# A change to a kernel

A Trainium2 kernel in raw Bass. Each change is traced through the code before it is run; then its result is given, and at the end why.

## The inputs

From the reference program:

~~~python
kernel_name = 'mk_adj_preln_d4_adj_r2_cc2d4e'
~~~

The reference program's inputs, by name, type and shape:

~~~text
x: float32 [8, 1024, 128]
adj: float32 [8, 1024, 1024]
L0_gnn_eps: float32 [1]
L0_gnn_W1: float32 [128, 256]
L0_gnn_b1: float32 [256]
L0_gnn_W2: float32 [256, 128]
L0_gnn_b2: float32 [128]
L1_gnn_W: float32 [128, 128]
L1_gnn_b: float32 [128]
L2_gnn_W_q: float32 [128, 128]
L2_gnn_W_k: float32 [128, 128]
L2_gnn_W_v: float32 [128, 128]
L2_gnn_W_e: float32 [8, 1]
L2_gnn_W_o: float32 [128, 128]
L3_gnn_W: float32 [4, 128, 128]
L3_gnn_w1: float32 [4, 128]
L3_gnn_b1: float32 [4]
L3_gnn_w2: float32 [4, 128]
L3_gnn_b2: float32 [4]
L3_gnn_alpha: float32 [4]
L3_gnn_bias: float32 [4, 128]
~~~

## The kernel

This version passes the check below. Parts that the changes do not touch are left out, as marked.

~~~python
from contextlib import ExitStack
import numpy as np
import concourse.bass as bass
from concourse import mybir
F32 = mybir.dt.float32
BF16 = mybir.dt.bfloat16
I32 = mybir.dt.int32
ALU = mybir.AluOpType
ACT = mybir.ActivationFunctionType
AX = mybir.AxisListType
P = 128
MASKED = -1.0e30
# ... lines 13 to 16 left out
def graph_layers(nc, x_in, adj, eps0, W1, b1, W2, b2, Wg, bg, Wq, Wk, Wv, We, Wo,
                 W3, w31, b31, w32, b32, alpha, bias3, out, scratch, shifts):
    NB, N, D = x_in.shape
    T = N // P
    C1 = W1.shape[1] // P
    H = We.shape[0]
    HD = D // H
    H3 = W3.shape[0]
    HALF = 512
    NH = N // HALF
    PARTS = 3
    KS = 6 * HD
    RING = 8
    SCALE = float(HD) ** -0.5
    assert D == P and C1 * P == W1.shape[1] and NH == 2 and (T * H + T + T * H3) % RING == 0 and H == 8 and T == 8
    HT = T // 2
    TILES = T * H + T + T * H3
    uses, count = {}, [0] * 4
    def use(unit, *key):
        uses[key] = (unit, count[unit])
        count[unit] += 1
    for t in range(T):
        use(0, "adjT", t)
    use(0, "agg", 0)
    use(1, "hid", 0)
    use(0, "hid", 1)
    use(1, "mlp", 0)
    use(0, "mlp", 1)
    use(1, "agg", 1)
    use(0, "lin1", 0)
    use(1, "lin1", 1)
    use(2, "hT", 2)
# ... lines 49 to 60 stand in the diff
        for h in range(H):
            use(h % 2, "score", j, h)
    for g in range(2):
        use(g, "oN", g)
    use(2, "oT")
    use(3, "wo", 0)
    use(0, "wo", 1)
    use(1, "hT", 3)
    use(2, "f2")
    use(3, "amax")
    use(0, "f1", 0)
    use(1, "f1", 1)
    use(2, "ca")
    for t in range(T):
        use(t % 2, "fts", t)
    for h in range(H3):
        use(h % 2, "num", h)
        use(2, "den", h)
        if h:
            use(3, "denT", h - 1)
        if h + 2 < H3:
            use(3, "f1", h + 2)
    use(3, "denT", H3 - 1)
    for t in range(T):
        use(2 + t % 2, "tail", t)
    with ExitStack() as ctx:
        def sb(name, shape, dt=F32):
            return ctx.enter_context(nc.sbuf_tensor(name, shape, dt))
        def sem(name):
# ... lines 90 to 95 stand in the diff
        b1c = sb("b1c", [P, C1])
        b2r = sb("b2r", [P, P])
        bgr = sb("bgr", [P, P])
        wT = sb("wT", [P, 5, P])
        w3 = sb("w3", [P, H3, P])
        b3r = sb("b3r", [P, H3, P])
        u12 = sb("u12", [P, 2, H3])
        u1rep = sb("u1rep", [P, H3, P])
        col = sb("col", [P, 64])
        epsc, wec, b31c, b32c, alc = col[:, 0:1], col[:, 1:1 + H], col[:, 10:10 + H3], col[:, 14:14 + H3], col[:, 18:18 + H3]
        oneE, one, wabs, wpos, oma, mhalf = col[:, 22:23], col[:, 23:24], col[:, 24:24 + H], col[:, 32:32 + H], col[:, 40:40 + H3], col[:, 48:48 + T]
        wneg = col[:, 56:56 + H]
# ... lines 108 to 113 stand in the diff
        m0 = sb("m0", [P, N])
        stacks = sb("stacks", [P, 2 * H * N], BF16)
        qs = stacks[:, 0:H * N].rearrange("p (h n) -> p h n", h=H)
        ks = stacks[:, H * N:].rearrange("p (h n) -> p h n", h=H)
        s32 = stacks[:, :].bitcast(F32)
        vals = s32[:, 0:T * H3 * P].rearrange("p (t h d) -> p t h d", t=T, h=H3)
        numT = s32[:, T * H3 * P:].rearrange("p (h n) -> p h n", h=H3)
# ... lines 121 to 126 stand in the diff
        misc = sb("misc", [P, 3 * N])
        parts = misc[:, :].bitcast(BF16).rearrange("p (s k n) -> p s k n", s=2, k=PARTS)
        rho = misc[:, 0:2 * N].rearrange("p (h n) -> p h n", h=2)
        tail = misc[:, :].rearrange("p (k c) -> p k c", c=HALF)
        va = sb("va", [P, T, H, 32])
        denS = va[:, :, :, :].rearrange("p t h c -> p (t h c)").rearrange("p (h n) -> p h n", h=H3)
        xin = sb("xin", [P, T, P])
        x = sb("x", [P, T, P])
        hN = sb("hN", [P, T, P])
        hT = sb("hT", [P, N])
        tmpT = sb("tmpT", [P, N])
        caT = sb("caT", [P, N])
        drep = m0[:, :].rearrange("p (t h c) -> p t h c", t=T, h=H3)
# ... lines 140 to 142 left out
        amax, namax, asum, esum, ve, rstd, nm, deg, dinv, dpos, degc, re = [stat[:, i, :] for i in range(12)]
        mx = sb("mx", [P, H, T])
        mneg = sb("mneg", [P, H, T])
        mrow = sb("mrow", [4 * T, 2, P], BF16)
# ... lines 147 to 157 left out
        setup_pool = sem("setup_pool")
        setup_dve = sem("setup_dve")
        setup_pe = sem("setup_pe")
        adj_in = [sem(f"adj_in{i}") for i in range(T)]
# ... lines 162 to 167 stand in the diff
        x_stored = sem("x_stored")
        x_final = sem("x_final")
        full = [sem(f"full{i}") for i in range(4)]
# ... lines 171 to 177 left out
        mneg_ready = sem("mneg_ready")
# ... lines 179 to 181 left out
        h_ready = sem("h_ready")
        deg_ok = sem("deg_ok")
        parts_own = sem("parts_own")
        parts_ready = sem("parts_ready")
# ... lines 186 to 191 stand in the diff
        m0_ready = sem("m0_ready")
        pm_ready = sem("pm_ready")
        pm_used = sem("pm_used")
# ... lines 195 to 211 left out
        def wait_full(eng, b, *key):
            u, n = uses[key]
            eng.wait_ge(full[u], b * count[u] + n + 1)
            return U[u]
        def wait_free(b, *key):
            u, n = uses[key]
            nc.tensor.wait_ge(free[u], b * count[u] + n + 1)
            return U[u]
# ... lines 220 to 225 stand in the diff
            return ins.then_inc(free[uses[key][0]], 1)
        def filled(ins, *key):
            return ins.then_inc(full[uses[key][0]], 1)
# ... lines 229 to 233 left out
        def graphs(eng, prologue, main, between, epilogue):
            prologue()
            with eng.Fori(0, NB - 1) as b:
                main(b, True)
                between(b)
            main(NB - 1, False)
            epilogue(NB - 1)
        BETWEEN = [("agg", 0), ("tail", 0), ("agg", 1), ("agg", 2), ("tail", 1), ("agg", 3), ("tail", 2), ("agg", 4), ("agg", 5),
                   ("tail", 3), ("agg", 6), ("tail", 4), ("agg", 7), ("agg out", 0), ("tail", 5), ("hid", 0), ("tail", 6),
                   ("mlp", 0), ("tail", 7)]
        @block.sync
        def _(sp):
# ... lines 246 to 250 left out
            def load_adj(b):
                for t in range(T):
                    sp.dma_start(adjN[:, t, :], adj_v[bass.ds(b, 1), t].rearrange("a p m -> (a p) m")).then_inc(adj_in[t], 16)
            def load_x(b):
                sp.dma_start(xin[:, :, :], x_v[bass.ds(b, 1)].rearrange("a p t d -> (a p) t d")).then_inc(x_loaded, 16)
# ... lines 256 to 275 left out
            def main(b, more):
                wait_read(sp, b, "q")
                apart(sp)
                wait_read(sp, b, "k")
                for h in range(H):
                    for s, dst in enumerate((qs, ks)):
                        sp.dma_start(dst[0:HD, h, :], parts[h * HD:(h + 1) * HD, s, 0, :]).then_inc(stacked0[h], 16)
                for s in range(2):
                    sp.wait_ge(parts_ready, b * 2 + s + 1)
                    sp.dma_start(scratch[s].rearrange("k r n -> r k n"), parts[:, s, :, :]).then_inc(parts_out, 16)
                sp.wait_ge(parts_out, b * 32 + 32)
                for s, dst in ((0, qs), (1, ks)):
                    src = scratch[s].rearrange("k (h d) n -> k d h n", h=H)
                    order = (0, 0, 0, 1, 1, 2) if s == 0 else (0, 1, 2, 0, 1, 0)
                    for i, k in enumerate(order):
                        if i:
                            sp.dma_start(dst[i * HD:(i + 1) * HD, :, :], src[k]).then_inc(stacked, 16)
                for c in range(2):
                    wait_read(sp, b, "maxT", c)
                    sp.dma_start(shifts[c * 4 * N:(c + 1) * 4 * N].rearrange("(k p) -> k p", p=P), mrow[:, c, :]).then_inc(shift_out, 16)
                    sp.wait_ge(shift_out, b * 32 + 16 * c + 16)
# ... lines 297 to 303 stand in the diff
                    sp.wait_ge(x_taken, b + 1)
                    apart(sp)
                    load_x(b + 1)
            def store(b):
                sp.wait_ge(x_final, b * T + T)
                apart(sp)
                sp.dma_start(out_v[bass.ds(b, 1)].rearrange("a p t d -> (a p) t d"), hb[:, :, 0:P]).then_inc(x_stored, 16)
            graphs(sp, lambda: None, main, store, store)
            sp.wait_ge(x_stored, NB * 16)
        @block.gpsimd
        def _(pool):
            nc.gpsimd.memset(ident[:, :], 0.0).then_inc(setup_pool, 1)
# ... lines 316 to 318 left out
            nc.gpsimd.affine_select(out=ident[:, :], in_=ident[:, :], compare_op=ALU.not_equal, fill=1.0,
# ... lines 320 to 322 left out
            def norm(b, k):
                for half in range(2):
                    c = slice(half * HT, half * HT + HT)
                    pool.wait_ge(ln_var, b * 8 + 2 * k + half + 1)
                    nc.gpsimd.tensor_tensor(rstd[:, c], ve[:, c], mhalf[:, c], ALU.pow).then_inc(ln_rstd, 1)
            def stats(b):
# ... lines 329 to 337 stand in the diff
                for s, (name, src) in enumerate((("q", tmpT), ("k", m0))):
                    wait_read(pool, b, name)
                    nc.gpsimd.tensor_tensor(src[:, :], src[:, :], parts[:, s, 0, :], ALU.subtract).then_inc(parts_own, 1)
                    pool.wait_ge(parts_own, b * 4 + 2 * s + 1)
                    apart(pool)
                    nc.gpsimd.tensor_copy(parts[:, s, 1, :], src[:, :]).then_inc(parts_own, 1)
                    pool.wait_ge(parts_own, b * 4 + 2 * s + 2)
                    nc.gpsimd.tensor_tensor(parts[:, s, 2, :], src[:, :], parts[:, s, 1, :], ALU.subtract).then_inc(parts_ready, 1)
                pool.wait_ge(parts_ready, b * 2 + 2)
                apart(pool)
# ... lines 348 to 353 stand in the diff
                    s = (j % 2) * 2 * N
                    nc.gpsimd.tensor_tensor(pm[:, s:s + N], m0[:, :], adjT[:, j, :], ALU.add)
                    nc.gpsimd.tensor_tensor(pm[:, s + N:s + 2 * N], m0[:, :], adjT[:, j, :], ALU.subtract).then_inc(pm_ready, 1)
                norm(b, 3)
                pool.wait_ge(f2_part, b + 1)
                apart(pool)
                nc.gpsimd.partition_all_reduce(f2x, f2p, P, bass.bass_isa.ReduceOp.max).then_inc(f2_max, 1)
                pool.wait_ge(h_ready, b * 4 * T + 4 * T)
                pool.wait_ge(pm_used, b * T + T)
                for t in range(T):
                    nc.gpsimd.tensor_tensor(hb[:, t, :].rearrange("p (h d) -> p h d", h=H3), b3r[:, :, :],
                                            hN[:, t, :].unsqueeze(1).to_broadcast([P, H3, P]), ALU.add).then_inc(hb_ready, 1)
                if more:
                    stats(b + 1)
            def elu_sums(b, t):
                o = 3 * (t % 2)
                pool.wait_ge(elu_ready, b * T + t + 1)
                nc.gpsimd.tensor_tensor(tail[:, o, :], tail[:, o + 1, :], tail[:, o + 2, :], ALU.add).then_inc(elu_part, 1)
                pool.wait_ge(elu_part, b * 2 * T + 2 * t + 1)
                nc.gpsimd.tensor_tensor(tail[:, o, 0:2 * P], tail[:, o, 0:2 * P], tail[:, o, 2 * P:4 * P], ALU.add).then_inc(elu_part, 1)
                pool.wait_ge(elu_part, b * 2 * T + 2 * t + 2)
                nc.gpsimd.tensor_tensor(tail[:, o, 0:P], tail[:, o, 0:P], tail[:, o, P:2 * P], ALU.add).then_inc(elu_sum, 1)
# ... lines 376 to 388 stand in the diff
            act.wait_ge(setup_pe, 1)
            nc.scalar.activation(wT[:, :, :].rearrange("p k o -> p (k o)"), U[0][:, 0:5 * P], ACT.Copy).then_inc(setup_pe, 1)
            def normalise(b, k, src):
                for t in range(T):
                    if t % HT == 0:
                        act.wait_ge(ln_coef, b * 8 + 2 * k + t // HT + 1)
                    nc.scalar.activation(hN[:, t, :], src[:, t, :], ACT.Relu, bias=nm[:, t:t + 1],
                                         scale=rstd[:, t:t + 1]).then_inc(h_ready, 1)
            def sums(b, t):
                act.wait_ge(adj_max, b * T + t + 1)
                nc.scalar.activation(tmpT[:, :], adjN[:, t, :], ACT.Copy, accum_out=asum[:, t:t + 1]).then_inc(plain_sum, 1)
                act.wait_ge(plain_sum, b * T + t + 1)
                nc.scalar.activation(tmpT[:, :], adjN[:, t, :], ACT.Exp, bias=namax[:, t:t + 1],
                                     accum_out=esum[:, t:t + 1]).then_inc(adj_sum, 1)
                act.wait_ge(adj_sum, b * T + t + 1)
            def adj_turned(b, m, before=None):
                if before is not None:
                    act.wait_ge(mixed, before * T * H3 + (H3 - 1) * T + m + 1)
                to_sbuf(b, adjT[:, m, :], "adjT", m)
            def to_sbuf(b, dst, *key):
                u = wait_full(act, b, *key)
                freed(nc.scalar.activation(dst, u[:, :], ACT.Copy), *key)
            def hidden(b):
# ... lines 412 to 426 stand in the diff
                normalise(b, 2, x)
                to_sbuf(b, hT[:, :], "hT", 2)
                u = wait_full(act, b, "q")
                nc.scalar.activation(parts[:, 0, 0, :], u[:, :], ACT.Copy, scale=SCALE)
                freed(nc.scalar.activation(tmpT[:, :], u[:, :], ACT.Copy, scale=SCALE), "q")
# ... lines 432 to 440 stand in the diff
                for g, dst in ((0, tmpT), (1, hT)):
                    to_sbuf(b, dst[:, :], "pv", g)
                to_sbuf(b, hT[:, :], "oT")
                normalise(b, 3, x)
                to_sbuf(b, hT[:, :], "hT", 3)
# ... lines 446 to 450 left out
                for j in range(T):
                    if j == T - 1:
                        wait_read(act, b, "amax")
# ... lines 454 to 456 left out
                    act.wait_ge(tile_used, b * TILES + n - RING + 1)
                    nc.scalar.activation(ring[:, n % RING, :], adjT[:, j, :], ACT.Exp).then_inc(weights, 1)
                    act.wait_ge(weights, b * (T * H + T) + n + 1)
                    nc.scalar.activation(adjT[:, j, :], adjT[:, j, :], ACT.Exp, scale=PENALTY).then_inc(k_ready, 1)
                to_sbuf(b, caT[:, :], "ca")
                for h in range(H3):
# ... lines 463 to 465 left out
                    to_sbuf(b, numT[:, h, :], "num", h)
# ... lines 467 to 469 left out
                    freed(nc.scalar.activation(denS[:, h, :], u[:, 0:HALF], ACT.Copy), "den", h)
                    if h + 2 < H3:
                        exp_rho(b, h + 2)
                    if more and h < 2:
                        for t in range(h * HT, h * HT + HT):
                            sums(b + 1, t)
                    if more and h == 2:
                        normalise(b + 1, 0, xin)
# ... lines 478 to 488 left out
            def between(b):
                for what, t in BETWEEN:
                    if what == "tail":
                        elus(b, t)
                    elif what == "agg out":
# ... lines 494 to 500 stand in the diff
                normalise(0, 0, xin)
                for t in range(T):
# ... lines 503 to 509 stand in the diff
            for i in range(4):
                pe.sem_inc(free[i], 1)
            pe.wait_ge(setup_pool, 4)
            pe.wait_ge(w_in, 16 * N_W)
            for i in range(5):
                last = pe.transpose(U[0][:, i * P:(i + 1) * P], wnat[:, i, :], ident[:, :])
# ... lines 516 to 519 left out
            def half(ap, i):
                return ap[:, i * HALF:(i + 1) * HALF]
            def halves(u, lhsT, rhs):
                for i in range(NH):
                    last = pe.matmul(half(u, i), lhsT, half(rhs, i), start=True, stop=True)
                return last
            def aggregate(b, i, m, diag):
                u = wait_free(b, "agg", i) if m == 0 else U[uses["agg", i][0]]
                pe.wait_ge(h_ready, b * 4 * T + i * T + m + 1)
                for k in range(NH):
                    pe.matmul(half(u, k), hN[:, m, :], half(adjT[:, m, :], k), start=(m == 0), stop=False, skip_group_check=True)
                last = pe.matmul(u[:, m * P:(m + 1) * P], hN[:, m, :], diag, start=False, stop=(m == T - 1), skip_group_check=True)
                if m == T - 1:
                    filled(last, "agg", i)
            def node_rows(b, lhs, weights_T, *key):
                for k in range(2):
                    u = wait_free(b, *key, k)
                    for t in range(HT):
                        n = k * HT + t
                        last = pe.matmul(u[:, t * P:(t + 1) * P], lhs[:, n * P:(n + 1) * P], weights_T, start=True, stop=True)
                    filled(last, *key, k)
            def features_up(b, k, *key):
                u = wait_free(b, *key)
                for t in range(T):
                    pe.wait_ge(h_ready, b * 4 * T + k * T + t + 1)
# ... lines 545 to 548 left out
            def turn_adj(b, m):
                u = wait_free(b, "adjT", m)
# ... lines 551 to 562 left out
            def mlp_out(b):
                for c in range(C1):
                    made(b, "hid", c)
                for k in range(2):
                    u = wait_free(b, "mlp", k)
                    for t in range(HT):
                        n = k * HT + t
                        for c in range(C1):
                            last = pe.matmul(u[:, t * P:(t + 1) * P], hid[:, c, n * P:(n + 1) * P], w2[:, c, :], start=(c == 0), stop=(c == C1 - 1))
                    filled(last, "mlp", k)
            def attend(b, j, g, k):
# ... lines 574 to 576 left out
                for h4 in range(4):
                    h = 4 * g + h4
                    last = pe.matmul(pv[32 * h4:32 * h4 + 32, k * HALF:(k + 1) * HALF], va[:, j, h, :],
                                     half(ring[:, (j * H + h) % RING, :], k),
# ... lines 581 to 583 left out
            def sum_columns(b, h, j):
                d = wait_free(b, "den", h) if j == 1 else U[uses["den", h][0]]
                n = T * H + T + h * T + j
                for par in range(2):
                    for k in range(NH):
                        c = 32 * (par * NH + k)
                        last = pe.matmul(d[c:c + 32, 0:HALF], drep[:, j - 1 + par, h, :], half(ring[:, (n - 1 + par) % RING, :], k),
                                         start=(j == 1), stop=(j == T - 1), tile_position=(0, c), skip_group_check=True)
                last.then_inc(tile_used, 2)
            def turn_sums(b, h):
                u = wait_free(b, "denT", h)
                made(b, "den", h)
                for c in range(HALF // P):
                    last = pe.matmul(u[:, c * 4:c * 4 + 4], denS[:, h, c * P:(c + 1) * P], ident[:, 0:P:32], start=True, stop=True)
                filled(last, "denT", h)
            def f1_rows(b, h):
                u = wait_free(b, "f1", h)
                filled(halves(u, u1rep[:, h, :], hT), "f1", h)
            def main(b, more):
                for m in range(T):
                    aggregate(b, 1, m, ident[:, :])
                made(b, "agg", 1)
                node_rows(b, tmpT, wT[:, 0, :], "lin1")
                features_up(b, 2, "hT", 2)
                made(b, "hT", 2)
                u = wait_free(b, "q")
                filled(halves(u, wT[:, 1, :], hT), "q")
                u = wait_free(b, "k")
                filled(halves(u, wT[:, 2, :], hT), "k")
                u = wait_free(b, "v")
                for t in range(T):
                    last = pe.matmul(u[:, t * P:(t + 1) * P], hT[:, t * P:(t + 1) * P], wT[:, 3, :], start=True, stop=True)
# ... lines 616 to 625 stand in the diff
                pe.wait_ge(ones_row, b + 1)
                made(b, "v")
                for g in range(2):
                    wait_free(b, "pv", g)
                for j in range(T):
                    for g in range(2):
# ... lines 632 to 634 left out
                        for h4 in range(4):
                            h = 4 * g + h4
                            u = wait_free(b, "score", j, h)
                            filled(halves(u, ks[0:KS + 1, h, j * P:(j + 1) * P], qs[0:KS + 1, h, :]), "score", j, h)
# ... lines 639 to 643 left out
                pe.sem_inc(full[uses["pv", 0][0]], 1)
                pe.sem_inc(full[uses["pv", 1][0]], 1)
                for g, src in ((0, tmpT), (1, hT)):
                    u = wait_free(b, "oN", g)
                    made(b, "pv", g)
                    for t in range(T):
                        last = pe.transpose(u[:, t * P:(t + 1) * P], src[:, t * P:(t + 1) * P], ident[:, :])
                    filled(last, "oN", g)
# ... lines 652 to 654 left out
                for t in range(T):
                    last = pe.transpose(u[:, t * P:(t + 1) * P], hN[:, t, :], ident[:, :])
# ... lines 657 to 665 left out
                u = wait_free(b, "amax")
# ... lines 667 to 687 left out
                pe.sem_inc(full[uses[("ca",)][0]], 1)
# ... lines 689 to 691 left out
                for h in range(H3):
# ... lines 693 to 709 left out
                    pe.sem_inc(full[uses["den", h][0]], 1)
# ... lines 711 to 713 left out
            def turn_shifts(b, c):
                u = wait_free(b, "maxT", c)
                pe.wait_ge(mneg_ready, b * 2 + c + 1)
                apart(pe)
                filled(pe.transpose(u[0:4 * T, 0:P], mneg[:, 4 * c:4 * c + 4, :].rearrange("p h t -> p (h t)"), ident[:, :]), "maxT", c)
            def finish_rows(b, t):
# ... lines 720 to 724 left out
                for h in range(H3):
                    pe.transpose(u[:, h * P:(h + 1) * P], numT[:, h, t * P:(t + 1) * P], ident[:, :])
                filled(pe.matmul(u[:, HALF:2 * HALF], caT[:, t * P:(t + 1) * P], w3_all, start=True, stop=True), "tail", t)
            def between(b):
                for what, t in BETWEEN:
# ... lines 730 to 735 left out
                    elif what == "mlp":
                        mlp_out(b + 1)
            def prologue():
                for t in range(T):
                    turn_adj(0, t)
                for m in range(T):
                    aggregate_0(0, m)
                hidden(0)
                mlp_out(0)
            graphs(pe, prologue, main, between, lambda b: [finish_rows(b, t) for t in range(T)])
        @block.vector
        def _(dve):
            V = nc.vector
            k = [0]
            def setup(ins):
                k[0] += 1
                ins.then_inc(own_main, 1)
                dve.wait_ge(own_main, k[0])
# ... lines 754 to 759 stand in the diff
            setup(V.tensor_scalar(wabs, wabs, TINY, None, ALU.max))
            setup(V.tensor_scalar(wpos, wec, 0.0, None, ALU.max))
            setup(V.tensor_scalar(signf[:, :], wec, 0.0, float(N), ALU.is_lt, ALU.mult))
            setup(V.tensor_copy(signi[:, :], signf[:, :]))
            setup(V.tensor_scalar(oma, alc, -1.0, 1.0, ALU.mult, ALU.add))
            for i in range(2):
                setup(V.tensor_tensor(utmp[:, :, :], w3[:, :, :], w3v[:, i, :, :], ALU.mult))
                setup(V.tensor_reduce(u12[:, i, :], utmp[:, :, :], AX.X, ALU.add))
            for h in range(H3):
                setup(V.tensor_copy(u1rep[:, h, :], u12[:, 0, h:h + 1].to_broadcast([P, P])))
            dve.sem_inc(setup_dve, 3)
            SET = k[0]
            sign = [dve.value_load(signi[0:1, h:h + 1], min_val=0, max_val=N) for h in range(H)]
            chains = {"stats": (own_stats, OWN_STATS, 0),
                      "main": (own_main, OWN_MAIN, SET), "tail": (own_tail, OWN_TAIL, 0)}
            steps = {}
            def begin(b, phase):
                steps[phase] = [b, 0]
            def own(phase, ins):
                s, per_graph, base = chains[phase]
                steps[phase][1] += 1
                b, c = steps[phase]
                ins.then_inc(s, 1)
                s_at = b * per_graph + base + c
                dve.wait_ge(s, s_at)
            def end(phase):
                assert steps[phase][1] == chains[phase][1], (phase, steps[phase][1])
            def own_freed(b, ins, *key):
                freed(ins, *key)
                wait_read(dve, b, *key)
            def layer_norm(b, i, src, phase, ready=None, with_degree=False):
                for k in range(2):
                    if ready:
                        ready(k)
                    for t in range(k * HT, k * HT + HT):
                        last = V.bn_stats(st[:, t, :], src[:, t, :])
                    own(phase, last)
                    apart(dve)
                    for t in range(k * HT, k * HT + HT):
                        last = V.bn_aggr(mv[:, t, :], st[:, t, :])
                    own(phase, last)
                    c = slice(k * HT, k * HT + HT)
                    V.tensor_scalar(ve[:, c], mv[:, c, 1], LN_EPS, None, ALU.add).then_inc(ln_var, 1)
                for k in range(2):
                    c = slice(k * HT, k * HT + HT)
                    dve.wait_ge(ln_rstd, b * 8 + 2 * i + k + 1)
                    if with_degree:
                        own(phase, V.tensor_tensor(rstd[:, c], rstd[:, c], dinv[:, c], ALU.mult))
                    V.scalar_tensor_tensor(nm[:, c], mv[:, c, 0], -1.0, rstd[:, c], ALU.mult, ALU.mult).then_inc(ln_coef, 1)
            def half_nodes(u):
                return u[:, 0:HALF].rearrange("p (t d) -> p t d", t=HT)
            def adj_max_tile(b, t):
                dve.wait_ge(adj_in[t], b * 16 + 16)
                own("stats", V.tensor_reduce(amax[:, t:t + 1], adjN[:, t, :], AX.X, ALU.max))
                V.tensor_scalar(namax[:, t:t + 1], amax[:, t:t + 1], -1.0, None, ALU.mult).then_inc(adj_max, 1)
            def first_norm(b):
                dve.wait_ge(x_loaded, b * 16 + 16)
                layer_norm(b, 0, xin, "stats")
            def degrees(b):
                dve.wait_ge(adj_sum, b * T + T)
                own("stats", V.tensor_scalar(deg, asum, 1.0, None, ALU.add))
                V.tensor_scalar(degc, deg, 1e-30, None, ALU.max).then_inc(deg_ok, 1)
                dve.wait_ge(deg_ok, b * 2 + 2)
                own("stats", V.tensor_scalar(deg, deg, 0.0, None, ALU.is_gt))
# ... lines 824 to 842 stand in the diff
                    ins = V.tensor_tensor(hN[:, c, :], half_nodes(u), dinv[:, c].unsqueeze(2).to_broadcast([P, HT, P]), ALU.mult)
                    own_freed(b, ins, "lin1", k)
                    own("main", V.tensor_tensor(hN[:, c, :], hN[:, c, :], bgr[:, :].unsqueeze(1).to_broadcast([P, HT, P]), ALU.add))
                    own("main", V.scalar_tensor_tensor(x[:, c, :], hN[:, c, :], 0.0, x[:, c, :], ALU.max, ALU.add))
                layer_norm(b, 2, x, "main")
# ... lines 848 to 875 stand in the diff
                        n = j * H + h
                        u = wait_full(dve, b, "score", j, h)
                        if n >= RING:
                            dve.wait_ge(tile_used, b * TILES + n - RING + 1)
# ... lines 880 to 887 stand in the diff
                dve.wait_ge(pm_ready, b * T + T)
                V.tensor_copy(m0[:, :].rearrange("p (t d) -> p t d", t=T), amax.unsqueeze(2).to_broadcast([P, T, P])).then_inc(amrep_ready, 1)
                own("main", V.tensor_tensor(r2[:, :, :], oma.unsqueeze(2).to_broadcast([P, H3, T]), re.unsqueeze(1).to_broadcast([P, H3, T]), ALU.mult))
                for g in range(2):
                    u = wait_full(dve, b, "oN", g)
                    o4 = u[:, :].rearrange("p (t h d) -> p t h d", t=T, h=4)
                    own("main", V.reciprocal(rden[:, :, :], o4[:, :, :, HD]))
                    for hh in range(4):
                        ins = V.tensor_tensor(hN[:, :, (g * 4 + hh) * HD:(g * 4 + hh + 1) * HD], o4[:, :, hh, 0:HD],
                                              rden[:, :, hh].unsqueeze(2).to_broadcast([P, T, HD]), ALU.mult)
                    own_freed(b, ins, "oN", g)
                def add_wo(k):
                    u = wait_full(dve, b, "wo", k)
                    c = slice(k * HT, (k + 1) * HT)
                    own_freed(b, V.tensor_tensor(x[:, c, :], x[:, c, :], half_nodes(u), ALU.add), "wo", k)
                layer_norm(b, 3, x, "main", ready=add_wo)
                u = wait_full(dve, b, "f2")
                own_freed(b, V.tensor_tensor(f2[:, :, :], u[:, 0:T * H3].rearrange("p (t h) -> p t h", t=T),
                                             b32c.unsqueeze(1).to_broadcast([P, T, H3]), ALU.add), "f2")
                V.tensor_reduce(f2p, f2[:, :, :].rearrange("p t h -> p h t"), AX.X, ALU.max).then_inc(f2_part, 1)
                dve.wait_ge(f2_max, b + 1)
                own("main", V.tensor_tensor(cb, b31c, f2x, ALU.add))
                own("main", V.tensor_scalar(cb, cb, -(1.0 - LEAK), None, ALU.mult))
                V.tensor_tensor(f2m[:, :, :], f2[:, :, :], f2x.unsqueeze(1).to_broadcast([P, T, H3]), ALU.subtract).then_inc(f2_mid, 1)
                am = wait_full(dve, b, "amax")
                for j in range(T):
                    ins = V.tensor_tensor(adjT[:, j, :], adjT[:, j, :], am[:, :], ALU.subtract)
                    if j < T - 1:
                        ins.then_inc(d_ready, 1)
                    else:
                        freed(ins, "amax")
# ... lines 919 to 923 left out
                V.tensor_copy(drep[:, :, :, :], dj[:, :, :].unsqueeze(3).to_broadcast([P, T, H3, 32])).then_inc(drep_ready, 1)
                if more:
                    begin(b + 1, "stats")
                for h in range(H3):
                    wait_read(dve, b, "f1", h)
                    own("main", V.tensor_scalar(rho[:, h % 2, :], rho[:, h % 2, :], 1.0, None, ALU.min))
                    for j in range(T):
# ... lines 931 to 933 left out
                        dve.wait_ge(tile_used, b * TILES + n - RING + 1)
                        V.scalar_tensor_tensor(ring[:, n % RING, :], rho[:, h % 2, :], tj[:, j, h:h + 1], adjT[:, j, :],
                                               ALU.max, ALU.mult).then_inc(mixed, 1)
# ... lines 937 to 946 left out
                own("main", V.tensor_tensor(r1[:, :, :], r1[:, :, :], alc.unsqueeze(2).to_broadcast([P, H3, T]), ALU.mult))
                end("main")
            def columns(b, h):
                u = wait_full(dve, b, "denT", h)
                d4 = u[:, 0:16].rearrange("p (c g) -> p c g", g=4)
                for k in range(NH):
                    last = V.tensor_copy(den[:, h, k * 4:k * 4 + 4], d4[:, :, k])
                own("main", last)
                for k in range(NH):
                    last = V.tensor_tensor(den[:, h, k * 4:k * 4 + 4], den[:, h, k * 4:k * 4 + 4], d4[:, :, NH + k], ALU.add)
                own_freed(b, last, "denT", h)
            def combine(b, t):
# ... lines 959 to 963 left out
                for h in range(H3):
                    ins = V.scalar_tensor_tensor(tail[:, o, h * P:(h + 1) * P], u[:, h * P:(h + 1) * P], r1[:, h, t:t + 1],
                                                 hb[:, t, h * P:(h + 1) * P], ALU.mult, ALU.add)
                own("tail", ins)
                for h in range(H3):
                    ins = V.scalar_tensor_tensor(tail[:, o, h * P:(h + 1) * P], u[:, HALF + h * P:HALF + (h + 1) * P], r2[:, h, t:t + 1],
                                                 tail[:, o, h * P:(h + 1) * P], ALU.mult, ALU.add)
                freed(ins, "tail", t)
            def finish(b, t):
                o = 3 * (t % 2)
                dve.wait_ge(elu_sum, b * T + t + 1)
                own("tail", V.tensor_scalar(tail[:, o, 0:P], tail[:, o, 0:P], 1.0 / H3, -1.0, ALU.mult, ALU.add))
                V.tensor_tensor(hb[:, t, 0:P], x[:, t, :], tail[:, o, 0:P], ALU.add).then_inc(x_final, 1)
# ... lines 977 to 982 stand in the diff
                finish(b, T - 2)
                finish(b, T - 1)
                end("tail")
                layer_0(b + 1)
            def prologue():
                begin(0, "stats")
                for t in range(T):
# ... lines 990 to 995 stand in the diff
                for t in range(T):
                    combine(b, t)
                finish(b, T - 2)
                finish(b, T - 1)
                end("tail")
            graphs(dve, prologue, main, between, epilogue)
# ... lines 1002 to 1022 left out
~~~

## The check

Each version is built for the chip and then run in the instruction-level simulator with its race detector on. The run must end, and the outputs must be finite and agree with the reference within bounds. A version can fail by a data race, a semaphore race, a deadlock, NaN or inf, wrong values, a read of memory that it has not written, or a refusal by the build. The simulator fills memory that was never written with NaN and refuses most reads of bytes that still belong to an earlier tile. The race detector takes semaphore waits and drains, with what follows from them, as order. Queue order serves between TensorE's matmuls and transposes, except in the row-tile case below; on another engine it does not order a compute instruction's write after an earlier compute instruction's read, whatever the distance. It also counts as data races, when nothing orders them, two engines on one PSUM bank and 32-partition quadrant, reads included; two matmuls from different row tiles of one tiling mode into one bank and quadrant; and two Pool instructions in which different Q7 cores both read or both write the same 16 partitions, the cores being counted from each operand's start partition. A wait on an engine's compute instruction covers its earlier compute instructions. Most reads of SBUF or PSUM bytes last written under another tensor's name are refused, padding included.

## Change 1, to the kernel above

~~~diff
--- before.py
+++ after.py
@@ -49,12 +49,19 @@
     use(3, "q")
     use(0, "k")
     use(1, "v")
+    DIRECT = 2
+    MAX_ORDER = [0, 2, 3, 4, 1, 5, 6, 7]
     for h in range(H):
-        for t in range(T):
-            use((h * T + t + 2) % 4, "max", h, t)
-        if h == 4:
+        for i, t in enumerate(MAX_ORDER):
+            use((h * T + i + 2) % 4, "max", h, t)
+        if h == 5:
             use(2, "maxT", 0)
     use(3, "maxT", 1)
+    FOLDS = 6
+    fold_order = []
+    for h in range(H):
+        fold_order += [(h - 1, 3), (h, 0), (h - 1, 4), (h - 1, 5), (h, 1), (h, 2)] if h else [(h, 0), (h, 1), (h, 2)]
+    fold_order += [(H - 1, 3), (H - 1, 4), (H - 1, 5)]
     use(2, "pv", 0)
     use(3, "pv", 1)
     for j in range(T):
@@ -90,6 +97,7 @@
             return ctx.enter_context(nc.semaphore(name))
         U = [ctx.enter_context(nc.psum_tensor(f"U{i}", [P, N], F32)) for i in range(4)]
         ident = sb("ident", [P, P])
+        identB = sb("identB", [P, P], BF16)
         identE = sb("identE", [P, P])
         w1 = sb("w1", [P, C1 * P])
         w2 = sb("w2", [P, C1, P])
@@ -108,6 +116,9 @@
         signf = sb("signf", [P, H])
         signi = sb("signi", [P, H], I32)
         adjN = sb("adjN", [P, T, N])
+        adjB = adjN[:, :, :].rearrange("p t n -> p (t n)").bitcast(BF16).rearrange("p (t n) -> p t n", t=T)
+        mask0 = sb("mask0", [P, N], BF16)
+        maskN = [mask0[:, :]] + [adjB[:, t - 1, 0:N] for t in range(1, T)]
         adjT = sb("adjT", [P, T, N])
         pm = sb("pm", [P, 2 * 2 * N])
         hb = pm[:, :].rearrange("p (t c) -> p t c", t=T)
@@ -121,6 +132,7 @@
         ring = sb("ring", [P, RING, N])
         hid = ring[:, 0:C1, :]
         flat = ring[:, :, :].rearrange("p k n -> p (k n)")
+        folds = flat.bitcast(BF16).rearrange("p (s k n) -> p s k n", s=2, k=RING)
         wnat = flat[:, 0:5 * P].rearrange("p (k d) -> p k d", k=5)
         w3v = flat[:, N:2 * N].rearrange("p (k h d) -> p k h d", k=2, h=H3)
         utmp = flat[:, 2 * N:2 * N + H3 * P].rearrange("p (h d) -> p h d", h=H3)
@@ -162,6 +174,7 @@
         adj_max = sem("adj_max")
         adj_sum = sem("adj_sum")
         plain_sum = sem("plain_sum")
+        mask_ready = sem("mask_ready")
         x_loaded = sem("x_loaded")
         x_taken = sem("x_taken")
         x_based = sem("x_based")
@@ -186,6 +199,7 @@
         parts_out = sem("parts_out")
         stacked0 = [sem(f"stacked0_{h}") for h in range(H)]
         stacked = sem("stacked")
+        folded = sem("folded")
         shift_out = sem("shift_out")
         shift_in = [sem(f"shift_in{c}") for c in range(2)]
         ones_row = sem("ones_row")
@@ -220,6 +234,8 @@
         def wait_read(eng, b, *key):
             u, n = uses[key]
             eng.wait_ge(free[u], b * count[u] + n + 2)
+        def wait_fold(eng, b, h, step):
+            eng.wait_ge(folded, b * FOLDS * H + fold_order.index((h, step)) + 1)
         def apart(eng):
             eng.sem_inc(passed, 1)
         def freed(ins, *key):
@@ -297,7 +313,7 @@
                     sp.dma_start(qs[KS:KS + 1, 4 * c:4 * c + 4, :].rearrange("a h n -> a (h n)"),
                                  shifts[c * 4 * N:(c + 1) * 4 * N].unsqueeze(0)).then_inc(shift_in[c], 16)
                 if more:
-                    for t in range(T - 4, T):
+                    for t in MAX_ORDER[-4:]:
                         wait_read(sp, b, "max", H - 1, t)
                         apart(sp)
                     load_adj(b + 1)
@@ -329,9 +345,8 @@
                 norm(b, 0)
                 pool.wait_ge(deg_ok, b * 2 + 1)
                 nc.gpsimd.tensor_tensor(dpos, degc, mhalf, ALU.pow).then_inc(deg_ok, 1)
-            def start(b):
-                pool.wait_ge(x_loaded, b * 16 + 16)
-                nc.gpsimd.tensor_tensor(x[:, :, :], xin[:, :, :], b2r[:, :].unsqueeze(1).to_broadcast([P, T, P]), ALU.add).then_inc(x_based, 1)
+                pool.wait_ge(h_ready, b * 4 * T + T)
+                nc.gpsimd.tensor_tensor(xin[:, :, :], xin[:, :, :], b2r[:, :].unsqueeze(1).to_broadcast([P, T, P]), ALU.add).then_inc(x_based, 1)
             def main(b, more):
                 norm(b, 1)
                 norm(b, 2)
@@ -348,6 +363,12 @@
                 nc.gpsimd.memset(ks[KS:KS + 1, :, :], 1.0).then_inc(ones_row, 1)
                 pool.wait_ge(ones_row, b + 1)
                 for j in range(T):
+                    if j:
+                        pool.wait_ge(pm_ready, b * T + j)
+                    else:
+                        pool.wait_ge(parts_ready, b * 2 + 2)
+                    apart(pool)
+                    nc.gpsimd.tensor_scalar(m0[:, :], adjT[:, j, :], 0.0, MASKED, ALU.is_equal, ALU.mult).then_inc(m0_ready, 1)
                     pool.wait_ge(m0_ready, b * T + j + 1)
                     if j >= 2:
                         pool.wait_ge(pm_used, b * T + j - 1)
@@ -376,13 +397,8 @@
             def between(b):
                 for t in range(T):
                     elu_sums(b, t)
-                pool.wait_ge(x_final, b * T + T)
-                start(b + 1)
                 pool.wait_ge(x_stored, b * 16 + 16)
-            def prologue():
-                stats(0)
-                start(0)
-            graphs(pool, prologue, main, between, lambda b: [elu_sums(b, t) for t in range(T)])
+            graphs(pool, lambda: stats(0), main, between, lambda b: [elu_sums(b, t) for t in range(T)])
         @block.scalar
         def _(act):
             act.wait_ge(w_in, 16 * N_W)
@@ -412,15 +428,15 @@
                 for c in range(C1):
                     u = wait_full(act, b, "hid", c)
                     freed(nc.scalar.activation(hid[:, c, :], u[:, :], ACT.Relu, bias=b1c[:, c:c + 1]), "hid", c)
-            def xin_done(b):
-                act.wait_ge(x_based, b + 1)
-                act.sem_inc(x_taken, 1)
             def exp_rho(b, h):
                 u = wait_full(act, b, "f1", h)
                 if h >= 2:
                     act.wait_ge(mixed, b * T * H3 + (h - 1) * T)
                 freed(nc.scalar.activation(rho[:, h % 2, :], u[:, :], ACT.Exp, bias=cb[:, h:h + 1],
                                            scale=-(1.0 - LEAK)), "f1", h)
+            def shift_row(b, c):
+                u = wait_full(act, b, "maxT", c)
+                freed(nc.scalar.activation(mrow[:, c, :], u[0:4 * T, 0:P], ACT.Copy), "maxT", c)
             def main(b, more):
                 normalise(b, 1, x)
                 to_sbuf(b, tmpT[:, :], "agg", 1)
@@ -432,9 +448,15 @@
                 u = wait_full(act, b, "v")
                 nc.scalar.activation(va[:, :, :, HD:32], one.unsqueeze(1).unsqueeze(1).to_broadcast([P, T, H, 32 - HD]), ACT.Copy)
                 freed(nc.scalar.activation(va[:, :, :, 0:HD], u[:, :].rearrange("p (t h d) -> p t h d", t=T, h=H), ACT.Copy), "v")
-                for c in range(2):
-                    u = wait_full(act, b, "maxT", c)
-                    freed(nc.scalar.activation(mrow[:, c, :], u[0:4 * T, 0:P], ACT.Copy), "maxT", c)
+                for h in range(H):
+                    if h >= 2:
+                        wait_fold(act, b, h - 2, FOLDS - 1)
+                    for t in MAX_ORDER:
+                        if t >= DIRECT:
+                            to_sbuf(b, folds[:, h % 2, t - DIRECT, :], "max", h, t)
+                    if h == 5:
+                        shift_row(b, 0)
+                shift_row(b, 1)
                 for n in range(T * H):
                     wait_read(act, b, "score", n // H, n % H)
                     nc.scalar.activation(ring[:, n % RING, :], ring[:, n % RING, :], ACT.Exp).then_inc(weights, 1)
@@ -494,7 +516,6 @@
                         to_sbuf(b + 1, tmpT[:, :], "agg", 0)
                     elif what == "hid":
                         hidden(b + 1)
-                xin_done(b + 1)
             def prologue():
                 for t in range(T):
                     sums(0, t)
@@ -503,7 +524,6 @@
                     adj_turned(0, t)
                 to_sbuf(0, tmpT[:, :], "agg", 0)
                 hidden(0)
-                xin_done(0)
             graphs(act, prologue, main, between, lambda b: [elus(b, t) for t in range(T)])
         @block.tensor
         def _(pe):
@@ -616,10 +636,17 @@
                 filled(last, "v")
                 for h in range(H):
                     pe.wait_ge(stacked0[h], b * 32 + 32)
-                    for t in range(T):
+                    for t in MAX_ORDER:
                         u = wait_free(b, "max", h, t)
-                        filled(halves(u, qs[0:HD, h, t * P:(t + 1) * P], ks[0:HD, h, :]), "max", h, t)
-                    if h == 4:
+                        for i in range(NH):
+                            last = pe.matmul(half(u, i), qs[0:HD, h, t * P:(t + 1) * P], half(ks[0:HD, h, :], i), start=True, stop=t < DIRECT)
+                        if t >= DIRECT:
+                            if h == 0:
+                                pe.wait_ge(mask_ready, b * T + t + 1)
+                            for i in range(NH):
+                                last = pe.matmul(half(u, i), identB[:, :], half(maskN[t], i), start=False, stop=True)
+                        filled(last, "max", h, t)
+                    if h == 5:
                         turn_shifts(b, 0)
                 turn_shifts(b, 1)
                 pe.wait_ge(stacked, b * 160 + 160)
@@ -754,6 +781,7 @@
             dve.wait_ge(w_in, 16 * N_W)
             dve.wait_ge(setup_pool, 4)
             setup(V.tensor_scalar(oneE, epsc, 1.0, None, ALU.add))
+            setup(V.tensor_copy(identB[:, :], ident[:, :]))
             setup(V.tensor_scalar(identE[:, :], ident[:, :], oneE, None, ALU.mult))
             setup(V.tensor_scalar(wneg, wec, -1.0, None, ALU.mult))
             setup(V.tensor_tensor(wabs, wec, wneg, ALU.max))
@@ -824,19 +852,20 @@
                 own("stats", V.tensor_tensor(dinv, deg, dpos, ALU.mult))
                 own("stats", V.reciprocal(re, esum))
                 end("stats")
+            def masks(b):
+                wait_full(dve, b, "adjT", T - 1)
+                for t in range(T):
+                    V.tensor_scalar(maskN[t], adjN[:, t, :], 0.0, MASKED, ALU.is_equal, ALU.mult).then_inc(mask_ready, 1)
             def layer_0(b):
-                for t in range(T):
-                    if t == 0:
-                        wait_full(dve, b, "adjT", T - 1)
-                    V.tensor_scalar(adjN[:, t, :], adjN[:, t, :], 0.0, MASKED, ALU.is_equal, ALU.mult)
                 dve.wait_ge(x_based, b + 1)
                 for k in range(2):
                     u = wait_full(dve, b, "mlp", k)
-                    own_x = V.tensor_tensor(x[:, k * HT:(k + 1) * HT, :], x[:, k * HT:(k + 1) * HT, :], half_nodes(u), ALU.add)
-                    freed(own_x, "mlp", k)
+                    c = slice(k * HT, (k + 1) * HT)
+                    freed(V.tensor_tensor(x[:, c, :], xin[:, c, :], half_nodes(u), ALU.add), "mlp", k)
             def main(b, more):
                 begin(b, "main")
                 layer_norm(b, 1, x, "main", ready=lambda k: wait_read(dve, b, "mlp", k), with_degree=True)
+                dve.sem_inc(x_taken, 1)
                 for k in range(2):
                     c = slice(k * HT, (k + 1) * HT)
                     u = wait_full(dve, b, "lin1", k)
@@ -848,28 +877,50 @@
                 u = wait_full(dve, b, "k")
                 V.tensor_copy(parts[:, 1, 0, :], u[:, :])
                 freed(V.tensor_copy(m0[:, :], u[:, :]), "k")
-                def mask_T(j):
-                    if j:
-                        dve.wait_ge(pm_ready, b * T + j)
+                def fold(h, step):
+                    width = HALF >> max(step - 1, 0)
+                    if step < 2:
+                        wait_read(dve, b, "max", h, DIRECT + 3 * step + 2)
+                        f = folds[:, h % 2, 3 * step:3 * step + 3, :]
                     else:
-                        dve.wait_ge(parts_ready, b * 2 + 2)
-                    V.tensor_scalar(m0[:, :], adjT[:, j, :], 0.0, MASKED, ALU.is_equal, ALU.mult).then_inc(m0_ready, 1)
+                        wait_fold(dve, b, h, step - 1)
+                        f = folds[:, h % 2, 0:T - DIRECT, :]
+                    if step == FOLDS - 1:
+                        ins = V.tensor_reduce(mx[:, h, DIRECT:T], f[:, :, 0:2 * width], AX.X, ALU.max)
+                    else:
+                        ins = V.tensor_tensor(f[:, :, 0:width], f[:, :, 0:width], f[:, :, width:2 * width], ALU.max)
+                    ins.then_inc(folded, 1)
+                def direct_max(h, t):
+                    u = wait_full(dve, b, "max", h, t)
+                    apart(dve)
+                    freed(V.tensor_tensor_reduce(u[:, :], u[:, :], maskN[t], 1.0, 3.0 * MASKED, ALU.add, ALU.max,
+                                                 mx[:, h, t:t + 1]), "max", h, t)
+                def shifts_of(c):
+                    wait_fold(dve, b, 4 * c + 3, FOLDS - 1)
+                    for t in range(DIRECT):
+                        wait_read(dve, b, "max", 4 * c + 3, t)
+                    g = slice(4 * c, 4 * c + 4)
+                    own("main", V.tensor_tensor(mneg[:, g, :], wpos[:, g].unsqueeze(2).to_broadcast([P, 4, T]),
+                                                amax.unsqueeze(1).to_broadcast([P, 4, T]), ALU.mult))
+                    own("main", V.tensor_tensor(mneg[:, g, :], mneg[:, g, :], mx[:, g, :], ALU.add))
+                    V.tensor_scalar(mneg[:, g, :], mneg[:, g, :], -1.0, None, ALU.mult).then_inc(mneg_ready, 1)
                 for h in range(H):
-                    if h == 5:
-                        mask_T(0)
-                    for t in range(T):
-                        u = wait_full(dve, b, "max", h, t)
-                        apart(dve)
-                        freed(V.tensor_tensor_reduce(u[:, :], u[:, :], adjN[:, t, :], 1.0, 3.0 * MASKED, ALU.add, ALU.max,
-                                                     mx[:, h, t:t + 1]), "max", h, t)
-                    if h % 4 == 3:
-                        for t in range(T - 4, T):
-                            wait_read(dve, b, "max", h, t)
-                        c = slice(h - 3, h + 1)
-                        own("main", V.tensor_tensor(mneg[:, c, :], wpos[:, c].unsqueeze(2).to_broadcast([P, 4, T]),
-                                                    amax.unsqueeze(1).to_broadcast([P, 4, T]), ALU.mult))
-                        own("main", V.tensor_tensor(mneg[:, c, :], mneg[:, c, :], mx[:, c, :], ALU.add))
-                        V.tensor_scalar(mneg[:, c, :], mneg[:, c, :], -1.0, None, ALU.mult).then_inc(mneg_ready, 1)
+                    direct_max(h, 0)
+                    if h:
+                        fold(h - 1, 3)
+                    fold(h, 0)
+                    if h:
+                        fold(h - 1, 4)
+                    direct_max(h, 1)
+                    if h:
+                        fold(h - 1, 5)
+                    fold(h, 1)
+                    fold(h, 2)
+                    if h == 4:
+                        shifts_of(0)
+                for step in range(3, FOLDS):
+                    fold(H - 1, step)
+                shifts_of(1)
                 for j in range(T):
                     dve.wait_ge(pm_ready, b * T + j + 1)
                     for h in range(H):
@@ -880,8 +931,6 @@
                         ins = V.scalar_tensor_tensor(ring[:, n % RING, :], pm[:, bass.ds(sign[h] + (j % 2) * 2 * N, N)],
                                                      wabs[:, h:h + 1], u[:, :], ALU.mult, ALU.add)
                         freed(ins, "score", j, h)
-                        if h == 0 and j + 1 < T:
-                            mask_T(j + 1)
                     wait_read(dve, b, "score", j, H - 2)
                     wait_read(dve, b, "score", j, H - 1)
                     dve.sem_inc(pm_used, 1)
@@ -977,6 +1026,7 @@
                 dve.wait_ge(x_final, b * T + t + 1)
             def between(b):
                 begin(b, "tail")
+                masks(b + 1)
                 for what, t in BETWEEN:
                     if what == "tail":
                         combine(b, t)
@@ -990,6 +1040,7 @@
                     adj_max_tile(0, t)
                 first_norm(0)
                 degrees(0)
+                masks(0)
                 layer_0(0)
             def epilogue(b):
                 begin(b, "tail")
~~~

### Trace

1. The diff, hunk by hunk.
   - Uses: DIRECT=2, MAX_ORDER, units of "max" by position, "maxT" 0 after h=5, and fold_order with FOLDS=6.
   - Memory: identB (bf16), adjB as a bf16 view of adjN, mask0, maskN, and folds as a bf16 view of ring.
   - Semaphores: mask_ready and folded, with helper wait_fold.
   - Sync engine: the four waits before load_adj follow MAX_ORDER[-4:].
   - Pool: b2r is added into xin inside stats; start is gone; Pool now writes m0 masks from adjT.
   - Scalar: xin_done is gone; tiles t>=2 of "max" go to folds; shift_row is added.
   - TensorE: for t>=2 a second matmul adds the mask through identB.
   - Vector: identB setup, masks, layer_0 from xin, x_taken, fold, direct_max, shifts_of; mask_T is gone; masks is called in between and prologue.

2. Aliasing of maskN. adjN is [P, 8, 1024] fp32, so a row t is 4096 bytes. The bf16 view has 2048 elements per row. `adjB[:, t - 1, 0:N]` is therefore the first 2048 bytes of row t-1, that is adjN[:, t-1, 0:512]. maskN[0] is mask0, maskN[1] lies over adjN row 0, maskN[7] over row 6. Is any row overwritten before its own mask is computed? Mask t reads row t and writes row t-1, in ascending order, so the intended values are right if instructions finish in order.

3. Ordering inside masks. The body is `wait_full(dve, b, "adjT", T - 1)`, then for each t `V.tensor_scalar(maskN[t], adjN[:, t, :], ...).then_inc(mask_ready, 1)`.
   - t=0 reads row 0 (bytes 0..4095) and writes mask0. mask_ready goes to 1.
   - t=1 reads row 1 and writes bytes 0..2047 of row 0.
   - t=4 reads row 4 and writes the first half of row 3, which t=3 read.
   - t=7 writes the first half of row 6, which t=6 read.
   
   What orders t=1's write after t=0's read? The only wait stands ahead of the loop; mask_ready is incremented but DVE does not wait on it inside the loop. No own(), drain or other wait stands between. The check states that on engines other than TensorE queue order does not order a write after an earlier read. The Trainium skill's VectorE page likewise calls the per-op DRAIN a start-to-start gap and not a visibility fence. This pair is unordered: seven such pairs per call. The accesses overlap in 2048 bytes on all 128 partitions.

4. Does the surrounding code separate such pairs elsewhere? In finish, the hb instruction reads x and `dve.wait_ge(x_final, b * T + t + 1)` follows before layer_0 rewrites x. On Pool, `pool.wait_ge(pm_ready, b * T + j)` stands before m0 is rewritten. The removed mask loop wrote adjN[:, t, :] in place, each instruction touching only its own row, so it needed no such wait. The new row offset creates the dependency. The finding stands.

5. Earlier readers of adjN by other engines. TensorE transposes end before adjT T-1 is full. Scalar sums end before degrees, which has `dve.wait_ge(adj_sum, b * T + T)`, called before masks(0) in the prologue. The call of degrees for b+1 is in left-out lines. These close as far as printed.

6. TensorE mask read. At h=0 it waits mask_ready b*8+t+1: 3 for t=2, 8 for t=7. DVE increments in t order. Types: identB, mask and q/k are all bf16. The q·k matmuls have start=True on each 512-column bank, then the mask matmul has start=False on the same bank, so accumulation holds. Closed by `start=False, stop=True`.

7. Units of "max". For h, position i uses unit (8h+i+2)%4. The last four positions, t=1,5,6,7, use the four units, so MAX_ORDER[-4:] waits each unit's last "max" use. Frees come from DVE for t=0,1 and Scalar otherwise, yet a unit's next fill follows wait_free of its previous use, so increments are in order.

8. Folds. folds is [P, 2, 8, 1024] bf16: 32 KiB, equal to ring. Step 0 takes slots 0..2 at width 512, step 1 slots 3..5 at 512, steps 2, 3, 4 use 256, 128, 64, and step 5 reduces 64. fold(h,0) waits for t=4 to be freed and fold(h,1) for t=7. For h=0 the code issues 0,1,2; for h=3 it issues (2,3),(3,0),(2,4),(2,5),(3,1),(3,2); at the end (7,3),(7,4),(7,5). All match fold_order. Scalar reuses parity h%2 after wait_fold(h-2, 5). Ring writes in the score loop come after shifts_of(1), which waits fold(7,5). The result is only a softmax shift, so bf16 rounding is not a concern for its value.

9. Deadlock question. At h=5 Scalar needs fold(3,5), which DVE does in h=4 after direct_max(4,1); that needs U freed by direct_max(4,0) and Scalar's earlier tiles. shifts_of(0) runs at h=4 after fold(3,5). TensorE reaches turn_shifts(0) after h=5's tiles, and Scalar's shift_row(0) follows its own h=5 tiles. No cycle appears.

10. xin and x. Pool writes xin after h_ready b*32+8, when Scalar has normalised it. DVE reads it after x_based. x_taken is incremented after layer_norm's waits on "mlp", so both xin reads have finished. sp loads after x_taken b+1. Closed.

11. m0 on Pool. j=0 waits parts_ready b*2+2; j>=1 waits pm_ready b*8+j; m0_ready is waited before pm is formed. DVE's later m0 copy waits pm_ready b*8+8. Closed.

12. Setup counts. The additional setup for identB raises k, and SET=k[0] follows it. shifts_of has two own steps for each of two calls, as the removed block had. Growth in SBUF is 2304 bytes per partition; the total cannot be formed.

13. Weighing. The unordered overwrite of adjN[:, t-1] by mask t on VectorE is present in the prologue's masks(0), and on every schedule. No other fault was found. The forecast is a data race on adjN between consecutive mask instructions.

Verdict before the run: it fails with a data race (chance of passing: 10 in 100).

### Result

The version was refused by the build.

~~~text
AssertionError: ran out of SBUF while allocating tensor mx (dt.float32[128, 8, 8]); need 256B, have 96B (base=229248, top=229344)
  line 1071, in kernel: graph_layers(nc, *args, out, scratch, shifts)
  line 156, in graph_layers: mx = sb("mx", [P, H, T])
  line 95, in sb: return ctx.enter_context(nc.sbuf_tensor(name, shape, dt))
~~~

## Trying a fix

The build stops at `mx`: it needs 8*8*4 = 256 bytes per partition, and 229344 - 229248 = 96 remain. Change 1 adds `identB`, 128*2 = 256 bytes, and `mask0`, 1024*2 = 2048, so 2304 in all. `mneg` (256) and `mrow` (512) still follow, and likely more in left-out lines, so freeing 160 bytes is not enough. A repair has to return all 2304. `folds` uses slots 0 to 5 of 8, so its slot 7 of half 1, in ring row 7, can hold mask 0. The upper half of fp32 1.0 is bf16 1.0, so `ident` already contains `identB`. Both then cost nothing. The unordered row overwrite of step 3 stands behind the refusal; a wait on `mask_ready` mends it.

~~~diff
--- before.py
+++ after.py
@@ -98,5 +98,5 @@
         U = [ctx.enter_context(nc.psum_tensor(f"U{i}", [P, N], F32)) for i in range(4)]
         ident = sb("ident", [P, P])
-        identB = sb("identB", [P, P], BF16)
+        identB = ident[:, :].bitcast(BF16).rearrange("p (k c) -> p k c", c=2)[:, :, 1]
         identE = sb("identE", [P, P])
         w1 = sb("w1", [P, C1 * P])
@@ -118,6 +118,4 @@
         adjN = sb("adjN", [P, T, N])
         adjB = adjN[:, :, :].rearrange("p t n -> p (t n)").bitcast(BF16).rearrange("p (t n) -> p t n", t=T)
-        mask0 = sb("mask0", [P, N], BF16)
-        maskN = [mask0[:, :]] + [adjB[:, t - 1, 0:N] for t in range(1, T)]
         adjT = sb("adjT", [P, T, N])
         pm = sb("pm", [P, 2 * 2 * N])
@@ -134,4 +132,5 @@
         flat = ring[:, :, :].rearrange("p k n -> p (k n)")
         folds = flat.bitcast(BF16).rearrange("p (s k n) -> p s k n", s=2, k=RING)
+        maskN = [folds[:, 1, RING - 1, :]] + [adjB[:, t - 1, 0:N] for t in range(1, T)]
         wnat = flat[:, 0:5 * P].rearrange("p (k d) -> p k d", k=5)
         w3v = flat[:, N:2 * N].rearrange("p (k h d) -> p k h d", k=2, h=H3)
@@ -782,5 +781,4 @@
             dve.wait_ge(setup_pool, 4)
             setup(V.tensor_scalar(oneE, epsc, 1.0, None, ALU.add))
-            setup(V.tensor_copy(identB[:, :], ident[:, :]))
             setup(V.tensor_scalar(identE[:, :], ident[:, :], oneE, None, ALU.mult))
             setup(V.tensor_scalar(wneg, wec, -1.0, None, ALU.mult))
@@ -856,4 +854,5 @@
                 wait_full(dve, b, "adjT", T - 1)
                 for t in range(T):
+                    dve.wait_ge(mask_ready, b * T + t)
                     V.tensor_scalar(maskN[t], adjN[:, t, :], 0.0, MASKED, ALU.is_equal, ALU.mult).then_inc(mask_ready, 1)
             def layer_0(b):
~~~

The space total returns to that of the passing kernel. Mask 0 is read only by `direct_max`, and `shifts_of(1)` waits for its last read before scores refill row 7. Before it is written, `columns` likely orders the previous graph's ring reads. Each mask now waits for the one before it. The remaining risks are the stepped stationary view of `ident` and faults in code that has not yet run; a pass is more likely than not. Chance of passing: 72 in 100.

The patched version passed the check.

The run confirms the space repair and the wait together, though not on a chip; neither hunk was tested alone, so the wait is not proven needed. The patch cures the refusal: `identB` and mask 0 are now views, so no SBUF tensor is added. "A repair has to return all 2304" does not follow: 2304 is enough, but the need is the printed shortfall of 928 bytes plus whatever left-out tensors take. The forecast's "likely" on `columns` rests on left-out lines, since the calls of `columns` are not printed. `folds[:, 0, RING - 1, :]` is also spare.

## Why change 1 failed

SBUF tensors are allocated in the order of the code, so the tensor named by a refusal is where the space ran out, not necessarily the one that grew. Views such as `adjB`, `maskN` and `folds` take no space. Before the change the base at this tensor was 226944, which left 2400 bytes; `identB` and `mask0` took 2304 of them, and the 96 that remained do not hold the 256 of `mx`.

On a chip. The build refuses this version, so no program exists and nothing reaches a chip.

The trace in hindsight. Step 12 stopped too soon: "Growth in SBUF is 2304 bytes per partition; the total cannot be formed." The growth is right, but a lower bound of the total was within reach. With `C1` = 2 (two "hid" uses) and `H3` = 4, the printed allocations up to `caT` add up to 212072 bytes. `mx`, `mneg` and `mrow` take 1024 more, giving 213096. The Trainium skill's SBUF page gives about 208 KiB usable, 212992. The excess is 104 bytes before `stat`, whose 12 rows of 8 columns show at least 384 more if fp32, the default of `sb`. Without the change the same sum, 213480 less 2304, is 211176 and fits.

Step 13 forecast the data race on `adjN` from steps 3 and 4 as the failure, and that forecast was wrong. The build stops earlier, so that race was never run. It remains likely under the stated rule on queue order.

To carry over. When a change adds SBUF tensors, add up the printed allocations in bytes against about 208 KiB per partition, even if a few small ones are hidden. A printed sum past the limit decides the case; a printed sum under it does not, because left-out tensors count too.
